# A change to a kernel

A Trainium2 kernel in raw Bass. Each change is traced through the code before it is run; then its result is given, and at the end why.

## The inputs

From the reference program:

~~~python
kernel_name = 'mk_gnn_resnorm_d2_gnn_r8_2a0757'
~~~

The reference program's inputs, by name, type and shape:

~~~text
x: float32 [12500, 128]
src: int32 [200000]
dst: int32 [200000]
edge_attr_128: float32 [200000, 128]
L0_gnn_W_l: float32 [128, 128]
L0_gnn_W_r: float32 [128, 128]
L0_gnn_att: float32 [4, 32]
L0_gnn_bias: float32 [128]
L0_gnn_ln_gamma: float32 [128]
L0_gnn_ln_beta: float32 [128]
L1_gnn_W1: float32 [128, 128]
L1_gnn_b1: float32 [128]
L1_gnn_W2: float32 [128, 128]
L1_gnn_b2: float32 [128]
~~~

## The kernel

This version passes the check below. Parts that the changes do not touch are left out, as marked.

~~~python
from contextlib import ExitStack
import concourse.bass as bass
from concourse import mybir
F32 = mybir.dt.float32
I32 = mybir.dt.int32
ALU = mybir.AluOpType
ACT = mybir.ActivationFunctionType
AX = mybir.AxisListType
P = 128
D = 128
H = 4
C = D // H
T = 8
G = P * T
U = 4
UP = 10
R = 5
HC = C + 1
WC = H * HC + H
NA = 48
DW = D + H
PITCH = 144
BIG = 2.0 ** 112
GAT_SLOPE, MLP_SLOPE, EPS = 0.2, 0.01, 1e-5
SOFT_LINKS = 5
EXTRA = 0
LAST = 2
REAL = 12500
SPAN = 2 * P
LAG = 1
BACK = 3
AHEAD = 1
class Group:
    def __init__(self, j, c, u=U):
        self.j, self.c, self.u = j, c, u
    def __add__(self, n):
        return Group(self.j, self.c + n, self.u)
    def times(self, a, b=0):
        return a * self.c + b if self.j is None else self.j * (self.u * a) + (a * self.c + b)
    def use(self, a, b, ring=U):
        at = a * (self.c // ring) + b
        return at if self.j is None else self.j * (a * (self.u // ring)) + at
    def at_least(self, n):
        return self.j is not None or self.c >= n
# ... lines 45 to 54 left out
def sweep(eng, groups, step, ends=None, layer=0, back=1):
# ... lines 56 to 67 left out
def walk(eng, tag, groups, step, back, extra=0, wants=()):
# ... lines 69 to 95 left out
def wait_alone(eng, waits, sem, value):
    eng.wait_ge(sem, value)
    eng.sem_inc(waits, 1)
class Chain:
    def __init__(self, eng, sem):
        self.eng, self.sem, self.base, self.n = eng, sem, 0, 0
    def at(self, base, n=0):
        self.base, self.n = base, n
    def mark(self, ins):
        self.n += 1
        ins.then_inc(self.sem, 1)
    def link(self, ins):
        self.mark(ins)
        self.eng.wait_ge(self.sem, self.base + self.n)
def build(nc, a, out, edges, groups, blocks):
# ... lines 111 to 116 left out
    with ctx:
# ... lines 118 to 123 left out
        sums_table = nc.dram_tensor("sums_table", (nodes + P, WC), F32, kind="Internal").ap()
        e_table = nc.dram_tensor("e_table", (nodes, H), F32, kind="Internal").ap()
        x1_table = nc.dram_tensor("x1_table", (nodes, D), F32, kind="Internal").ap()
        rows = [sb(f"rows{s}", [P, T, PITCH]) for s in range(U)]
        ident = sb("ident", [P, P])
# ... lines 129 to 138 left out
        bias, gamma, beta, b2 = (sb(n, [P, D]) for n in ("bias", "gamma", "beta", "b2"))
# ... lines 140 to 150 left out
        spots = groups // U + LAST
        homes = sb("homes", [1, spots + 2], I32)
# ... lines 153 to 167 left out
        logits, fwd, run = (sb(n, [P, H * T]) for n in ("logits", "fwd", "run"))
# ... lines 169 to 194 left out
        pool_waits, pe_waits, v_waits, sp_waits, act_waits = (
            nc.alloc_semaphore(n) for n in ("pool_waits", "pe_waits", "v_waits", "sp_waits", "act_waits"))
        sems = {}
        def S(name):
            if name not in sems:
                sems[name] = nc.alloc_semaphore(name)
            return sems[name]
        def end_phase(*kept):
            ending = [n for n in sems if n not in kept]
            nc.clear_and_free_semaphores([sems[n] for n in ending])
            nc.all_engine_barrier()
            for n in ending:
                del sems[n]
# ... lines 208 to 228 left out
        def heads_of(t):
            return t.rearrange("p b (h c) -> p b h c", h=H)
        def two(t):
            return t[:, :].unsqueeze(1).to_broadcast([P, 2, D])
# ... lines 233 to 237 left out
                def load(q):
                    if q.at_least(2 * R):
                        sp.wait_ge(S("x_taken"), q.times(1, 1 - 2 * R))
                    s = q.c % (2 * R)
                    sp.dma_start(ring_x[s], x_pair[q.times(1)]).then_inc(S(f"x_in{s}"), 16)
# ... lines 243 to 256 left out
            def _(pool):
                pool.memset(ident[:, :], 0.0).then_inc(S("ident0"), 1)
                pool.wait_ge(S("ident0"), 1)
                pool.affine_select(out=ident[:, :], in_=ident[:, :], compare_op=ALU.not_equal, fill=1.0,
                                   base=0, pattern=[[-1, P]], channel_multiplier=1).then_inc(S("ident_ready"), 1)
                pool.iota(iota_i[:, :], pattern=[[1, P]], base=0, channel_multiplier=0).then_inc(S("iota_ready"), 1)
                pool.iota(ids_i[:, :], pattern=[[P, blocks]], base=0, channel_multiplier=1)\
                    .then_inc(S("iota_ready"), 1)
                def add_linear(q):
                    pool.wait_ge(S("self_summed"), q.times(1, 1))
                    e_of = e_self_pair[:, q.times(1)]
                    pool.tensor_tensor(e_of, e_of, ring_w[q.c % R][:, :, D:DW], ALU.add).then_inc(S("e_made"), 1)
                node_loop(pool, pairs, [(add_linear, 0)])
# ... lines 270 to 340 left out
                def link(ins):
                    nonlocal done
                    done += 1
                    ins.then_inc(S("node_chain"), 1)
                    v.wait_ge(S("node_chain"), done)
# ... lines 346 to 416 left out
        SET = 1864
        room = sums[:, :, :].rearrange("p b k -> p (b k)")
        msets = room[:, 3 * groups * T:3 * groups * T + (1 + LAST) * SET].rearrange("p (f w) -> p f w", w=SET)
        at_x, at_xl, at_sums, at_pair, at_tmp, at_stat = 0, 256, 520, 792, 808, 816
        at_agg, at_self, at_norm, at_out = 840, 1096, 1352, 1608
        def piece(k, at, width=2 * D):
            return msets[:, k, at:at + width]
        def in_two(t):
            return t.rearrange("p (b d) -> p b d", b=2)
        def sums_of(k0, k1):
            return msets[:, k0:k1, at_sums:at_sums + 2 * WC].rearrange("p f (b k) -> p f b k", b=2)
        def pair_of_weights(k0, k1):
            return msets[:, k0:k1, at_pair:at_pair + 4 * H].rearrange("p f (k b) -> p f k b", k=2)
        flat_h = [t[:, :, :].rearrange("p t d -> p (t d)") for t in ph]
        sum_bank = [flat_h[1][:, 0:2 * D], flat_h[1][:, 0:2 * D], flat_h[0][:, 0:2 * D], pT1[:, 0:2 * D]]
        out_of_bank = [flat_h[1][:, 512:512 + 2 * D], flat_h[1][:, 512:512 + 2 * D], flat_h[0][:, 512:512 + 2 * D], pT2[:, 0:2 * D]]
        def at_rows(table, eng, start, width):
            at = eng.snap(start, min_val=0, max_val=nodes - SPAN)
            return bass.AP(table.tensor, at * width, [[2 * width, P], [1, 2 * width]])
        def load_rows(eng, start, k, landed):
            for at, table, width in ((at_x, a["x"], D), (at_xl, xl_table, DW), (at_pair + 2 * H, e_table, H)):
                eng.dma_start(piece(k, at, 2 * width), at_rows(table, eng, start, width)).then_inc(S(landed), 16)
        def stats_at(k0, k1):
            return msets[:, k0:k1, at_stat:at_stat + 24].rearrange("p f (b s) -> p f b s", b=2)
        def merge_phase(g):
# ... lines 442 to 460 stand in the diff
            sp.dma_start(dst_near[s][:, :], bass.AP(a["dst"].tensor, g.times(G), [[T, P], [1, T + 2]]))\
              .then_inc(S(f"near_in0{s}"), 16)
            sp.dma_start(dst_row[s][:, 0:G + 2], bass.AP(a["dst"].tensor, g.times(G), [[0, P], [1, G + 2]]))\
# ... lines 464 to 469 left out
        with nc.Block() as block:
            @block.sync
            def _(sp):
                base, n, n_more, home = (sp.alloc_register(r) for r in ("sp_base", "sp_n", "sp_n_more", "sp_home"))
# ... lines 474 to 477 left out
                def step(g, near):
                    if g.j is None and g.c >= groups:
                        return
                    if merge_phase(g) == 3:
# ... lines 482 to 484 left out
                        wait_alone(sp, sp_waits, S("m_residual"), m.times(1, 1))
# ... lines 486 to 488 left out
                    span = near(g)
# ... lines 490 to 500 left out
                last_homes = [sp.alloc_register(f"sp_home{k}") for k in range(LAST)]
# ... lines 502 to 509 left out
            def _(pool):
                with pool.Fori(0, groups // U) as j:
                    for s in range(U):
                        wait_alone(pool, pool_waits, S(f"src_in0{s}"), j * 16 + 16)
                        wait_alone(pool, pool_waits, S(f"rows_free0{s}"), j + 1)
                        for t in range(T):
                            pool.indirect_dma_start(rows[s][:, t, 0:DW], None, xl_table[:, :],
                                                    bass.IndirectOffsetOnAxis(ap=src_idx[s][:, t:t + 1], axis=0))\
                                .then_inc(S(f"gathered0{s}"), 16)
            @block.tensor
            def _(pe):
# ... lines 521 to 528 left out
                pe.sem_inc(S("m_residual"), 1)
# ... lines 530 to 556 left out
                def attend(g):
# ... lines 558 to 560 left out
                    for t in range(T):
                        if t % 4 == 0:
                            pe.wait_ge(S("relu_ready"), g.times(2, 1 + t // 4))
                        ins = pe.matmul(out_t[:, t, :], relu_h[0][:, t, :], att_heads[:, :], start=(t == 0), stop=(t == T - 1))
# ... lines 565 to 569 left out
                def sum_up(g, span):
                    w = wmsg[g.c % 2]
                    def visit(k):
                        pe.reg_add(n_win, n_win, 1)
                        for t in range(T):
                            ins = pe.matmul(pA[k][:, 0:WC], edge_of[k][:, t, :], w[:, t, :],
                                            start=(t == 0), stop=(t == T - 1))
                        return ins
                    def further():
                        pe.reg_add(n_sum, n_sum, 1)
                        wait_alone(pe, pe_waits, S("edge_more_made"), count(n_sum))
                        visit(1).then_inc(S("edge_more_used"), 1)
                        wait_alone(pe, pe_waits, S("edge_more_used"), count(n_sum) + 1)
                        pe.sem_inc(S("summed"), 1)
                        wait_alone(pe, pe_waits, S("win_ready"), count(n_win))
                    further_windows(pe, n, span, further)
                    pe.wait_ge(S("edge_of_made"), g.times(1, 1))
                    ins = visit(0)
                    if not (g.j is None and g.c + 2 >= groups):
                        ins = turn_pens(g + 2)
                    ins.then_inc(S("summed"), 1)
                def pick_last(g):
# ... lines 592 to 612 stand in the diff
                def step(g, near):
                    more = not (g.j is None and g.c >= groups)
                    beyond = not (g.j is None and g.c + 1 >= groups)
# ... lines 616 to 622 left out
                    if more:
# ... lines 624 to 626 left out
                        pe.transpose(pT1[0:H, P:2 * P], run_h[:, :, 0], ident[:, :]).then_inc(S("ends_across"), 1)
                    if beyond:
                        targets(g + 1, near(g + 1))
                    if more:
                        wait_alone(pe, pe_waits, S("carry_ready"), g.times(1, 1))
# ... lines 632 to 642 left out
                    if g.at_least(1):
                        pick_last(g + -1)
# ... lines 645 to 660 stand in the diff
                act.reg_mov(n_win, 0)
                act.reg_mov(n_out, 0)
                count = lambda r: act.snap(r, min_val=1, max_val=1 << 20)
                home = act.alloc_register("act_home")
                act.sem_inc(S("x1_out"), 16)
# ... lines 666 to 704 stand in the diff
                   .then_inc(S("win_out"), 16)
                def relu(g):
                    for half, k in enumerate(range(0, T, 4)):
                        h = ph[0][:, k:k + 4, :]
                        act.wait_ge(S("h_ready"), g.times(2, half + 1))
                        act.activation(relu_h[0][:, k:k + 4, :], h, ACT.Relu, scale=1.0 - GAT_SLOPE)\
# ... lines 711 to 714 left out
                def keep(g, span, between):
                    def visit(k):
                        act.reg_add(n_win, n_win, 1)
                        act.reg_add(n_out, n_out, 16)
                        act.wait_ge(S("summed"), count(n_win))
                        act.wait_ge(S("win_out"), count(n_out))
                        act.activation(win[:, :], pA[k][:, 0:WC], ACT.Copy).then_inc(S("win_ready"), 1)
                        if k == 0 and not (g.j is None and g.c + 2 >= groups):
                            take_pens()
                        if merge_phase(g + 1) == 1:
                            wait_alone(act, act_waits, S("m_sums_in"), merge_of(g + 1).times(16, 16))
                        act.wait_ge(S("win_ready"), count(n_win))
                        at = act.snap(node, min_val=0, max_val=nodes - 1)
# ... lines 728 to 754 left out
                def node_one_hot(g):
                    of = node_of[g.c % 2][:, :]
                    act.wait_ge(S("distance_made"), g.times(1, 1))
                    act.activation(of, of, ACT.Relu, scale=-1.0, bias=one[:, :]).then_inc(S("node_of_made"), 1)
                def step(g, near):
# ... lines 760 to 776 left out
                    def exp_now():
                        if not (g.j is None and g.c >= groups):
                            exponentials(g)
# ... lines 780 to 788 stand in the diff
                        exp_now()
                        act.wait_ge(S("first_turned"), 2)
# ... lines 791 to 793 left out
                        enlarge(g + 2)
                    if merge_phase(g) == 4:
# ... lines 796 to 835 stand in the diff
                    "v_n", "v_n_hide", "v_n_hide_link", "v_n_sum", "v_n_sum_link"))
                for r in (n_hide, n_hide_link, n_sum, n_sum_link):
                    v.reg_mov(r, 0)
                count = lambda r: v.snap(r, min_val=1, max_val=1 << 20)
                for s in range(U):
                    v.sem_inc(S(f"rows_free0{s}"), 1)
                v.sem_inc(S("dst_taken0"), U)
                v.sem_inc(S("src_taken0"), U)
# ... lines 844 to 851 left out
                def further_one_hots(g, span):
                    s = g.c % U
                    first, ids = first_node[:, s:s + 1], dst_row[s][:, 1:1 + G].rearrange("n (p t) -> n p t", t=T)
                    def further():
                        v.reg_add(n_hide, n_hide, 1)
                        wait_alone(v, v_waits, S("node_of_made"), g.times(1, 1))
                        wait_alone(v, v_waits, S("node_more_used"), count(n_hide))
                        v.tensor_scalar(first, first, float(P), None, ALU.add).then_inc(S("more_chain"), 1)
# ... lines 860 to 909 left out
                def edge_one_hot(g, span):
# ... lines 911 to 914 left out
                    one_hot = lambda k: v.tensor_tensor(edge_of[k][:, :, :], dst_rel[:, :].unsqueeze(2).to_broadcast([P, T, P]),
                                                        near_row.unsqueeze(1).to_broadcast([P, T, P]), ALU.is_equal)
                    def further():
                        v.reg_add(n_sum, n_sum, 1)
                        wait_alone(v, v_waits, S("edge_more_used"), count(n_sum))
                        one_hot(1).then_inc(S("edge_more_made"), 1)
                        wait_alone(v, v_waits, S("edge_more_made"), count(n_sum))
                        v.tensor_scalar(dst_rel[:, :], dst_rel[:, :], -float(P), None, ALU.add)\
                         .then_inc(S("rel_chain"), 1)
                        wait_alone(v, v_waits, S("rel_chain"), count(n_sum))
                    further_windows(v, n, span, further)
                    one_hot(0).then_inc(S("edge_of_made"), 1)
                def shift(g):
# ... lines 928 to 935 left out
                    v.tensor_tensor(w[:, :, H * HC:WC], top[:, :, :].rearrange("p h t -> p t h"),
                                    is_last[g.c % 2][:, :].unsqueeze(2).to_broadcast([P, T, H]), ALU.mult)
                    v.tensor_tensor(shifted[:, :, T], from_f[:, :, 0], top[:, :, 0], ALU.subtract)
                    v.tensor_tensor(shifted[:, :, 0:T], by_head(logit), top[:, :, :], ALU.subtract)\
                     .then_inc(S("shifted_ready"), 1)
# ... lines 941 to 1038 stand in the diff
                def step(g, near):
                    last = g + -1
                    more = not (g.j is None and g.c >= groups)
# ... lines 1042 to 1074 left out
                    if phase == 1:
                        merge_weigh(m, 0, 1)
                    if phase == 2:
                        merge_root(m, 0, 1, "m_a")
# ... lines 1079 to 1092 stand in the diff
                        links[0] += 1
# ... lines 1094 to 1114 stand in the diff
        rel_all = rooms[:, 2 * groups * T:3 * groups * T].rearrange("p (g t) -> p g t", t=T)
        by_tile = [t[:, :].rearrange("p (t n) -> p t n", t=T) for t in node_of]
        edge_buf = [edge_of[0][:, :, :], edge_of[1][:, :, :], by_tile[0], by_tile[1]]
# ... lines 1118 to 1126 left out
        left = starts[:, windows:windows + 2]
        def in_range(g, n):
            return g.j is not None or 0 <= g.c < n
        with nc.Block() as block:
            @block.sync
            def _(sp):
                sp.dma_start(dst_all, bass.AP(a["dst"].tensor, 1, [[T, P], [G, groups], [1, T]])).then_inc(S("dsts_in"), 16)
                def rows_of(start):
                    at = sp.snap(start, min_val=0, max_val=nodes - P)
                    return bass.AP(x1_table.tensor, at * D, [[D, P], [1, D]])
                def load(g, parts=P):
                    s = g.c % U
                    sp.wait_ge(S("neigh_summed"), g.times(1, 1))
                    if g.at_least(BACK):
                        sp.dma_start(src_idx[s][:, :], bass.AP(a["src"].tensor, g.times(G), [[T, P], [1, T]]))\
                          .then_inc(S(f"src_in1{s}"), 16)
                    src = bass.AP(a["edge_attr"].tensor, g.times(G * D), [[T * D, parts], [1, T * D]])
                    sp.dma_start(attr[s][0:parts].rearrange("p t d -> p (t d)"), src).then_inc(S(f"attr_in{s}"), 16)
# ... lines 1145 to 1158 left out
            def _(pool):
                with pool.Fori(0, groups // U) as j:
                    for s in range(U):
                        wait_alone(pool, pool_waits, S(f"src_in1{s}"), j * 16 + 16)
                        for t in range(T):
                            pool.indirect_dma_start(rows[s][:, t, 0:D], None, x1_table[:, :],
                                                    bass.IndirectOffsetOnAxis(ap=src_idx[s][:, t:t + 1], axis=0))\
                                .then_inc(S(f"gathered1{s}"), 16)
            @block.tensor
            def _(pe):
# ... lines 1169 to 1171 left out
                def visit(bank, s, one_hot):
                    for k, m in enumerate((attr[s], rows[s][:, :, 0:D])):
                        for t in range(T):
                            ins = pe.matmul(bank, m[:, t, :], one_hot[:, t, :], start=(k == 0 and t == 0),
# ... lines 1176 to 1377 left out
    groups = -(-edges // (U * G)) * U
# ... lines 1379 to 1387 left out
    for name, of in (("W_l", "L0_gnn_W_l"), ("W_r", "L0_gnn_W_r"), ("bias", "L0_gnn_bias"), ("gamma", "L0_gnn_ln_gamma"),
                     ("beta", "L0_gnn_ln_beta"), ("W1", "L1_gnn_W1"), ("b1", "L1_gnn_b1"), ("W2", "L1_gnn_W2"),
                     ("b2", "L1_gnn_b2")):
# ... lines 1391 to 1398 left out
~~~

## The check

Each version is built for the chip and then run in the instruction-level simulator with its race detector on. The run must end, and the outputs must be finite and agree with the reference within bounds. A version can fail by a data race, a semaphore race, a deadlock, NaN or inf, wrong values, a read of memory that it has not written, or a refusal by the build. The simulator fills memory that was never written with NaN and refuses most reads of bytes that still belong to an earlier tile.

## Change 1, to the kernel above

~~~diff
--- before.py
+++ after.py
@@ -442,19 +442,104 @@
             return 0 if not g.at_least(1) else (g.c - 1) % U + 1
         def merge_of(g):
             return Group(g.j, (g.c - 1) // U, 1)
-        final = Group(None, groups // U, 1)
+        act_last = []
         neigh_t = xr[:, :, :].rearrange("p b d -> p (b d)")
         clear = -(-((blocks + 1) * P) // (groups // U))
-        def left_over(eng, tag, body, left, size):
-            span = [eng.alloc_register(f"{tag}_start"), eng.alloc_register(f"{tag}_count")]
+        def left_over(eng, tag, body, left, size, span=None):
             n, n16 = eng.alloc_register(f"{tag}_n"), eng.alloc_register(f"{tag}_n16")
-            eng.load(span, left)
+            if span is None:
+                span = [eng.alloc_register(f"{tag}_start"), eng.alloc_register(f"{tag}_count")]
+                eng.load(span, left)
             eng.reg_mov(n16, 16)
             def one_window():
                 body(span[0], lambda: eng.snap(n, min_val=1, max_val=1 << 20), lambda: eng.snap(n16, min_val=1, max_val=1 << 20))
                 eng.reg_add(span[0], span[0], size)
                 eng.reg_add(n16, n16, 16)
             further_windows(eng, n, span, one_window)
+        def add_up(pe, bank, parts):
+            for k, part in enumerate(parts):
+                ins = pe.matmul(bank, ident[:, :], part, start=(k == 0), stop=(k == len(parts) - 1))
+            return ins
+        def combine(pe, k):
+            return add_up(pe, in_two(sum_bank[k]), [in_two(piece(k, at_x)), two(bias), in_two(piece(k, at_agg)),
+                                                in_two(piece(k, at_self))])
+        def residual(pe, k):
+            return add_up(pe, in_two(out_of_bank[k]), [in_two(piece(k, at_x)), two(beta), in_two(piece(k, at_norm))])
+        def load_sums(act, start, k, landed):
+            act.dma_start(piece(k, at_sums, 2 * WC), at_rows(sums_table, act, start, WC)).then_inc(S(landed), 16)
+        def raise_pair(act, k0, k1):
+            both = msets[:, k0:k1, at_pair:at_pair + 4 * H]
+            return act.activation(both, both, ACT.Exp)
+        def scaled(act, k, of, bank):
+            st = piece(k, at_stat, 24).rearrange("p (b s) -> p b s", b=2)
+            for b in range(2):
+                ins = act.activation(in_two(of)[:, b, :], in_two(bank)[:, b, :], ACT.Identity,
+                                     bias=st[:, b, 10:11], scale=st[:, b, 9:10])
+            return ins
+        def guess(act, k0, k1, tag, n):
+            st = stats_at(k0, k1)
+            act.wait_ge(S(f"{tag}_var_eps"), n)
+            act.activation(st[:, :, :, 11], st[:, :, :, 8], ACT.Ln).then_inc(S(f"{tag}_log"), 1)
+            act.wait_ge(S(f"{tag}_log"), n)
+            act.activation(st[:, :, :, 9], st[:, :, :, 11], ACT.Exp, scale=-0.5).then_inc(S(f"{tag}_guess"), 1)
+        def weights_in(v, k0, k1, link):
+            su, pair = sums_of(k0, k1), pair_of_weights(k0, k1)
+            n = k1 - k0
+            den = su[:, :, :, 0:H * HC].rearrange("p f b (h k) -> p f b h k", k=HC)[:, :, :, :, C]
+            by_node = lambda t: t.rearrange("p f (b h) -> p f b h", b=2)
+            tmp, own, self_ = msets[:, k0:k1, at_tmp:at_tmp + 2 * H], pair[:, :, 0, :], pair[:, :, 1, :]
+            link(v.tensor_scalar(by_node(tmp), den, 0.0, -BIG, ALU.is_le, ALU.mult))
+            link(v.tensor_tensor(by_node(own), su[:, :, :, H * HC:WC], by_node(tmp), ALU.add))
+            link(v.tensor_tensor(tmp, own, self_, ALU.max))
+            return v.tensor_tensor(pair, pair, tmp.unsqueeze(2).to_broadcast([P, n, 2, 2 * H]), ALU.subtract)
+        def weights_out(v, k0, k1, link):
+            su, pair = sums_of(k0, k1), pair_of_weights(k0, k1)
+            n = k1 - k0
+            den = su[:, :, :, 0:H * HC].rearrange("p f b (h k) -> p f b h k", k=HC)[:, :, :, :, C]
+            by_node = lambda t: t.rearrange("p f (b h) -> p f b h", b=2)
+            tmp, own, self_ = msets[:, k0:k1, at_tmp:at_tmp + 2 * H], pair[:, :, 0, :], pair[:, :, 1, :]
+            link(v.tensor_tensor(by_node(tmp), den, by_node(own), ALU.mult))
+            link(v.tensor_tensor(tmp, tmp, self_, ALU.add))
+            link(v.reciprocal(tmp, tmp))
+            link(v.tensor_tensor(pair, pair, tmp.unsqueeze(2).to_broadcast([P, n, 2, 2 * H]), ALU.mult))
+        def weighted(v, k):
+            pair = pair_of_weights(k, k + 1)
+            spread = lambda i: pair[:, 0, i, :].rearrange("p (b h) -> p b h", b=2).unsqueeze(3).to_broadcast([P, 2, H, C])
+            num = sums_of(k, k + 1)[:, 0, :, 0:H * HC].rearrange("p b (h k) -> p b h k", k=HC)[:, :, :, 0:C]
+            v.tensor_tensor(heads_of(in_two(piece(k, at_agg))), num, spread(0), ALU.mult)
+            own = piece(k, at_xl, 2 * DW).rearrange("p (b d) -> p b d", b=2)[:, :, 0:D]
+            return v.tensor_tensor(heads_of(in_two(piece(k, at_self))), heads_of(own), spread(1), ALU.mult)
+        def stats_of(v, k, bank):
+            st = piece(k, at_stat, 24).rearrange("p (b s) -> p b s", b=2)
+            for b in range(2):
+                ins = v.bn_stats(st[:, b, 0:6], in_two(bank)[:, b, :])
+            return ins
+        def variances(v, k0, k1, tag, n):
+            wait_alone(v, v_waits, S(f"{tag}_stats"), n)
+            for k in range(k0, k1):
+                st = piece(k, at_stat, 24).rearrange("p (b s) -> p b s", b=2)
+                for b in range(2):
+                    ins = v.bn_aggr(st[:, b, 6:8], st[:, b, 0:6])
+            ins.then_inc(S(f"{tag}_var"), 1)
+            st = stats_at(k0, k1)
+            v.wait_ge(S(f"{tag}_var"), n)
+            v.tensor_scalar(st[:, :, :, 8], st[:, :, :, 7], EPS, None, ALU.add).then_inc(S(f"{tag}_var_eps"), 1)
+        def statistics(v, k, bank, tag, n):
+            stats_of(v, k, bank).then_inc(S(f"{tag}_stats"), 1)
+            variances(v, k, k + 1, tag, n)
+        def refine(v, k0, k1, tag, n):
+            st = stats_at(k0, k1)
+            guess, square = st[:, :, :, 9], st[:, :, :, 11]
+            v.wait_ge(S(f"{tag}_guess"), n)
+            v.tensor_tensor(square, guess, guess, ALU.mult).then_inc(S(f"{tag}_square"), 1)
+            v.wait_ge(S(f"{tag}_square"), n)
+            v.scalar_tensor_tensor(square, square, -0.5, st[:, :, :, 8], ALU.mult, ALU.mult).then_inc(S(f"{tag}_error"), 1)
+            v.wait_ge(S(f"{tag}_error"), n)
+            v.scalar_tensor_tensor(guess, square, 1.5, guess, ALU.add, ALU.mult).then_inc(S(f"{tag}_root"), 1)
+            v.wait_ge(S(f"{tag}_root"), n)
+            return v.scalar_tensor_tensor(st[:, :, :, 10], st[:, :, :, 6], -1.0, guess, ALU.mult, ALU.mult)
+        def by_gamma(v, k):
+            return v.tensor_tensor(in_two(piece(k, at_norm)), in_two(sum_bank[k]), two(gamma), ALU.mult)
         def load_group(sp, g):
             s = g.c % U
             sp.wait_ge(S("dst_taken0"), g.times(1, 1))
@@ -592,21 +677,12 @@
                     wait_alone(pe, pe_waits, S("win_ready"), count(n_win))
                     pe.matmul(pick, last_node[:, g.c % U:g.c % U + 1], win[:, :], start=True, stop=True)\
                       .then_inc(S("picked"), 1)
-                def add_up(bank, parts):
-                    for k, part in enumerate(parts):
-                        ins = pe.matmul(bank, ident[:, :], part, start=(k == 0), stop=(k == len(parts) - 1))
-                    return ins
-                def combine(k):
-                    return add_up(in_two(sum_bank[k]), [in_two(piece(k, at_x)), two(bias), in_two(piece(k, at_agg)),
-                                                        in_two(piece(k, at_self))])
-                def residual(k):
-                    return add_up(in_two(out_of_bank[k]), [in_two(piece(k, at_x)), two(beta), in_two(piece(k, at_norm))])
-                def merge_combine(m, k, f=0):
-                    pe.wait_ge(S("m_agg"), m.times(1, 1 + f))
-                    combine(k).then_inc(S("m_added"), 1)
-                def merge_residual(m, k, f=0):
-                    pe.wait_ge(S("m_gamma"), m.times(1, 1 + f))
-                    residual(k).then_inc(S("m_residual"), 1)
+                def merge_combine(m, k):
+                    pe.wait_ge(S("m_agg"), m.times(1, 1))
+                    combine(pe, k).then_inc(S("m_added"), 1)
+                def merge_residual(m, k):
+                    pe.wait_ge(S("m_gamma"), m.times(1, 1))
+                    residual(pe, k).then_inc(S("m_residual"), 1)
                 for _ in range(24):
                     pe.matmul(pA[0][:, 0:P], ident[:, :], ident[:, :], start=True, stop=True)
                 pe.matmul(pA[1][:, 256:512], ident[:, :], w_lr[:, 0:256], start=True, stop=True)
@@ -645,16 +721,6 @@
                     if merge_phase(g) == 3:
                         merge_residual(merge_of(g), 0)
                 sweep(pe, groups, step, spans)
-                for f in range(LAST):
-                    merge_combine(final, 1 + f, f)
-                for f in range(LAST):
-                    merge_residual(final, 1 + f, f)
-                def rest_products(start, n, n16):
-                    wait_alone(pe, pe_waits, S("rest_agg"), n())
-                    combine(0).then_inc(S("rest_added"), 1)
-                    wait_alone(pe, pe_waits, S("rest_gamma"), n())
-                    residual(0).then_inc(S("rest_residual"), 1)
-                left_over(pe, "pe0l", rest_products, homes[:, spots:spots + 2], SPAN)
             @block.scalar
             def _(act):
                 n, n_win, n_out, node = (act.alloc_register(r) for r in ("act_n", "act_n_win", "act_n_out", "act_node"))
@@ -666,39 +732,22 @@
                 act.load([home], homes[0:1, 0:1])
                 act.dma_start(e_table.rearrange("(q p b) h -> p q (b h)", p=P, b=2),
                               e_self[:, :, :].rearrange("p (q b) h -> p q (b h)", b=2)).then_inc(S("e_out"), 16)
-                def load_sums(start, k, landed):
-                    act.dma_start(piece(k, at_sums, 2 * WC), at_rows(sums_table, act, start, WC)).then_inc(S(landed), 16)
                 def merge_load(m):
                     wait_alone(act, act_waits, S("win_out"), count(n_out) + 16)
-                    load_sums(home, 0, "m_sums_in")
+                    load_sums(act, home, 0, "m_sums_in")
                 def next_home(m):
                     act.load([home], homes[0:1, bass.ds(m.times(1, 1), 1)])
-                def raise_pair(k0, k1):
-                    both = msets[:, k0:k1, at_pair:at_pair + 4 * H]
-                    return act.activation(both, both, ACT.Exp)
                 def merge_exp(m, k0, k1):
                     act.wait_ge(S("m_exp_in"), m.times(1, 1))
-                    raise_pair(k0, k1).then_inc(S("m_exp"), 1)
-                def scaled(k, of, bank):
-                    st = piece(k, at_stat, 24).rearrange("p (b s) -> p b s", b=2)
-                    for b in range(2):
-                        ins = act.activation(in_two(of)[:, b, :], in_two(bank)[:, b, :], ACT.Identity,
-                                             bias=st[:, b, 10:11], scale=st[:, b, 9:10])
-                    return ins
-                def guess(k0, k1, tag, n):
-                    st = stats_at(k0, k1)
-                    act.wait_ge(S(f"{tag}_var_eps"), n)
-                    act.activation(st[:, :, :, 11], st[:, :, :, 8], ACT.Ln).then_inc(S(f"{tag}_log"), 1)
-                    act.wait_ge(S(f"{tag}_log"), n)
-                    act.activation(st[:, :, :, 9], st[:, :, :, 11], ACT.Exp, scale=-0.5).then_inc(S(f"{tag}_guess"), 1)
+                    raise_pair(act, k0, k1).then_inc(S("m_exp"), 1)
                 def merge_scale(m, k):
                     act.wait_ge(S("m_a_offset"), m.times(1, 1))
-                    scaled(k, sum_bank[k], sum_bank[k]).then_inc(S("m_a_normed"), 1)
-                def merge_out(m, k, start, f=0):
+                    scaled(act, k, sum_bank[k], sum_bank[k]).then_inc(S("m_a_normed"), 1)
+                def merge_out(m, k, start):
                     act.wait_ge(S("m_b_offset"), m.times(1, 1))
-                    act.wait_ge(S("x1_out"), m.times(16, 16 + 16 * f))
-                    scaled(k, piece(k, at_out), out_of_bank[k]).then_inc(S("m_b_normed"), 1)
-                    wait_alone(act, act_waits, S("m_b_normed"), m.times(1, 1 + f))
+                    act.wait_ge(S("x1_out"), m.times(16, 16))
+                    scaled(act, k, piece(k, at_out), out_of_bank[k]).then_inc(S("m_b_normed"), 1)
+                    wait_alone(act, act_waits, S("m_b_normed"), m.times(1, 1))
                     act.dma_start(at_rows(x1_table, act, start, D), piece(k, at_out)).then_inc(S("x1_out"), 16)
                 zeros = bass.AP(sums_table.tensor, 0, [[WC, P], [P * WC, blocks + 1], [1, WC]])
                 act.dma_start(zeros, win[:, :].unsqueeze(1).to_broadcast([P, blocks + 1, WC]))\
@@ -780,9 +829,9 @@
                         if merge_phase(g) == 1:
                             merge_exp(merge_of(g), 0, 1)
                         if merge_phase(g) == 2:
-                            guess(0, 1, "m_a", merge_of(g).times(1, 1))
+                            guess(act, 0, 1, "m_a", merge_of(g).times(1, 1))
                         if merge_phase(g) == 4:
-                            guess(0, 1, "m_b", merge_of(g).times(1, 1))
+                            guess(act, 0, 1, "m_b", merge_of(g).times(1, 1))
                     if g.at_least(1):
                         keep(g + -1, near(g + -1), exp_now)
                     else:
@@ -796,40 +845,12 @@
                         merge_out(merge_of(g), 0, home)
                         next_home(merge_of(g))
                 sweep(act, groups, step, spans)
-                last_homes = [act.alloc_register(f"act_home{k}") for k in range(LAST)]
+                last_homes = act_last[:] = [act.alloc_register(f"act_home{k}") for k in range(LAST)]
                 act.load(last_homes, homes[0:1, spots - LAST:spots])
                 act.reg_add(n_out, n_out, 16)
                 wait_alone(act, act_waits, S("win_out"), count(n_out))
                 for f in range(LAST):
-                    load_sums(last_homes[f], 1 + f, "m_sums_in")
-                merge_exp(final, 1, 1 + LAST)
-                guess(1, 1 + LAST, "m_a", final.times(1, 1))
-                for f in range(LAST):
-                    merge_scale(final, 1 + f)
-                guess(1, 1 + LAST, "m_b", final.times(1, 1))
-                for f in range(LAST):
-                    merge_out(final, 1 + f, last_homes[f], f)
-                wait_alone(act, act_waits, S("x1_out"), 16 * spots + 16)
-                n64 = act.alloc_register("act_n64")
-                act.reg_mov(n64, 64)
-                def rest_scales(start, n, n16):
-                    load_rows(act, start, 0, "rest_rows_in")
-                    load_sums(start, 0, "rest_rows_in")
-                    wait_alone(act, act_waits, S("rest_rows_in"), act.snap(n64, min_val=64, max_val=1 << 20))
-                    act.reg_add(n64, n64, 64)
-                    act.sem_inc(S("rest_ready"), 1)
-                    wait_alone(act, act_waits, S("rest_exp_in"), n())
-                    raise_pair(0, 1).then_inc(S("rest_exp"), 1)
-                    guess(0, 1, "rest_a", n())
-                    wait_alone(act, act_waits, S("rest_a_offset"), n())
-                    scaled(0, sum_bank[0], sum_bank[0]).then_inc(S("rest_a_normed"), 1)
-                    guess(0, 1, "rest_b", n())
-                    wait_alone(act, act_waits, S("rest_b_offset"), n())
-                    scaled(0, piece(0, at_out), out_of_bank[0]).then_inc(S("rest_b_normed"), 1)
-                    wait_alone(act, act_waits, S("rest_b_normed"), n())
-                    act.dma_start(at_rows(x1_table, act, start, D), piece(0, at_out)).then_inc(S("rest_out"), 16)
-                    wait_alone(act, act_waits, S("rest_out"), n16())
-                left_over(act, "act0l", rest_scales, homes[:, spots:spots + 2], SPAN)
+                    load_sums(act, last_homes[f], 1 + f, "last_sums_in")
             @block.vector
             def _(v):
                 n, n_hide, n_hide_link, n_sum, n_sum_link = (v.alloc_register(r) for r in (
@@ -941,98 +962,28 @@
                     wait_alone(v, v_waits, S("shifted_ready"), g.times(1, 1))
                     assert soft.n == SOFT_LINKS
                 merging = Chain(v, S("merge_chain"))
-                def weights_in(k0, k1, link):
-                    su, pair = sums_of(k0, k1), pair_of_weights(k0, k1)
-                    n = k1 - k0
-                    den = su[:, :, :, 0:H * HC].rearrange("p f b (h k) -> p f b h k", k=HC)[:, :, :, :, C]
-                    by_node = lambda t: t.rearrange("p f (b h) -> p f b h", b=2)
-                    tmp, own, self_ = msets[:, k0:k1, at_tmp:at_tmp + 2 * H], pair[:, :, 0, :], pair[:, :, 1, :]
-                    link(v.tensor_scalar(by_node(tmp), den, 0.0, -BIG, ALU.is_le, ALU.mult))
-                    link(v.tensor_tensor(by_node(own), su[:, :, :, H * HC:WC], by_node(tmp), ALU.add))
-                    link(v.tensor_tensor(tmp, own, self_, ALU.max))
-                    return v.tensor_tensor(pair, pair, tmp.unsqueeze(2).to_broadcast([P, n, 2, 2 * H]), ALU.subtract)
-                def weights_out(k0, k1, link):
-                    su, pair = sums_of(k0, k1), pair_of_weights(k0, k1)
-                    n = k1 - k0
-                    den = su[:, :, :, 0:H * HC].rearrange("p f b (h k) -> p f b h k", k=HC)[:, :, :, :, C]
-                    by_node = lambda t: t.rearrange("p f (b h) -> p f b h", b=2)
-                    tmp, own, self_ = msets[:, k0:k1, at_tmp:at_tmp + 2 * H], pair[:, :, 0, :], pair[:, :, 1, :]
-                    link(v.tensor_tensor(by_node(tmp), den, by_node(own), ALU.mult))
-                    link(v.tensor_tensor(tmp, tmp, self_, ALU.add))
-                    link(v.reciprocal(tmp, tmp))
-                    link(v.tensor_tensor(pair, pair, tmp.unsqueeze(2).to_broadcast([P, n, 2, 2 * H]), ALU.mult))
-                def weighted(k):
-                    pair = pair_of_weights(k, k + 1)
-                    spread = lambda i: pair[:, 0, i, :].rearrange("p (b h) -> p b h", b=2).unsqueeze(3).to_broadcast([P, 2, H, C])
-                    num = sums_of(k, k + 1)[:, 0, :, 0:H * HC].rearrange("p b (h k) -> p b h k", k=HC)[:, :, :, 0:C]
-                    v.tensor_tensor(heads_of(in_two(piece(k, at_agg))), num, spread(0), ALU.mult)
-                    own = piece(k, at_xl, 2 * DW).rearrange("p (b d) -> p b d", b=2)[:, :, 0:D]
-                    return v.tensor_tensor(heads_of(in_two(piece(k, at_self))), heads_of(own), spread(1), ALU.mult)
-                def stats_of(k, bank):
-                    st = piece(k, at_stat, 24).rearrange("p (b s) -> p b s", b=2)
-                    for b in range(2):
-                        ins = v.bn_stats(st[:, b, 0:6], in_two(bank)[:, b, :])
-                    return ins
-                def variances(k0, k1, tag, n):
-                    wait_alone(v, v_waits, S(f"{tag}_stats"), n)
-                    for k in range(k0, k1):
-                        st = piece(k, at_stat, 24).rearrange("p (b s) -> p b s", b=2)
-                        for b in range(2):
-                            ins = v.bn_aggr(st[:, b, 6:8], st[:, b, 0:6])
-                    ins.then_inc(S(f"{tag}_var"), 1)
-                    st = stats_at(k0, k1)
-                    v.wait_ge(S(f"{tag}_var"), n)
-                    v.tensor_scalar(st[:, :, :, 8], st[:, :, :, 7], EPS, None, ALU.add).then_inc(S(f"{tag}_var_eps"), 1)
-                def statistics(k, bank, tag, n):
-                    stats_of(k, bank).then_inc(S(f"{tag}_stats"), 1)
-                    variances(k, k + 1, tag, n)
-                def refine(k0, k1, tag, n):
-                    st = stats_at(k0, k1)
-                    guess, square = st[:, :, :, 9], st[:, :, :, 11]
-                    v.wait_ge(S(f"{tag}_guess"), n)
-                    v.tensor_tensor(square, guess, guess, ALU.mult).then_inc(S(f"{tag}_square"), 1)
-                    v.wait_ge(S(f"{tag}_square"), n)
-                    v.scalar_tensor_tensor(square, square, -0.5, st[:, :, :, 8], ALU.mult, ALU.mult).then_inc(S(f"{tag}_error"), 1)
-                    v.wait_ge(S(f"{tag}_error"), n)
-                    v.scalar_tensor_tensor(guess, square, 1.5, guess, ALU.add, ALU.mult).then_inc(S(f"{tag}_root"), 1)
-                    v.wait_ge(S(f"{tag}_root"), n)
-                    return v.scalar_tensor_tensor(st[:, :, :, 10], st[:, :, :, 6], -1.0, guess, ALU.mult, ALU.mult)
-                def by_gamma(k):
-                    return v.tensor_tensor(in_two(piece(k, at_norm)), in_two(sum_bank[k]), two(gamma), ALU.mult)
                 def merge_in(m, k0, k1):
                     merging.at(m.times(7))
-                    if k0 == 0:
-                        wait_alone(v, v_waits, S("m_rows_in"), m.times(48, 48))
-                    else:
-                        v.wait_ge(S("last_rows_in"), 48 * LAST)
+                    wait_alone(v, v_waits, S("m_rows_in"), m.times(48, 48))
                     v.wait_ge(S("m_sums_in"), m.times(16, 16 * (k1 - k0)))
-                    weights_in(k0, k1, merging.link).then_inc(S("m_exp_in"), 1)
+                    weights_in(v, k0, k1, merging.link).then_inc(S("m_exp_in"), 1)
                 def merge_weigh(m, k0, k1):
                     merging.at(m.times(7), 3)
                     v.wait_ge(S("m_exp"), m.times(1, 1))
-                    weights_out(k0, k1, merging.link)
+                    weights_out(v, k0, k1, merging.link)
                     for k in range(k0, k1):
-                        weighted(k).then_inc(S("m_agg"), 1)
+                        weighted(v, k).then_inc(S("m_agg"), 1)
                 def merge_stats(m, k, tag):
                     if tag == "m_a":
                         v.wait_ge(S("m_added"), m.times(1, 1))
                     else:
                         v.wait_ge(S("m_residual"), m.times(1, 2))
-                    statistics(k, sum_bank[k] if tag == "m_a" else out_of_bank[k], tag, m.times(1, 1))
+                    statistics(v, k, sum_bank[k] if tag == "m_a" else out_of_bank[k], tag, m.times(1, 1))
                 def merge_root(m, k0, k1, tag):
-                    refine(k0, k1, tag, m.times(1, 1)).then_inc(S(f"{tag}_offset"), 1)
-                def last_stats(tag):
-                    for f in range(LAST):
-                        if tag == "m_a":
-                            v.wait_ge(S("m_added"), final.times(1, 1 + f))
-                        else:
-                            v.wait_ge(S("m_residual"), final.times(1, 2 + f))
-                        ins = stats_of(1 + f, sum_bank[1 + f] if tag == "m_a" else out_of_bank[1 + f])
-                    ins.then_inc(S(f"{tag}_stats"), 1)
-                    variances(1, 1 + LAST, tag, final.times(1, 1))
-                def merge_gamma(m, k, f=0):
-                    v.wait_ge(S("m_a_normed"), m.times(1, 1 + f))
-                    by_gamma(k).then_inc(S("m_gamma"), 1)
+                    refine(v, k0, k1, tag, m.times(1, 1)).then_inc(S(f"{tag}_offset"), 1)
+                def merge_gamma(m, k):
+                    v.wait_ge(S("m_a_normed"), m.times(1, 1))
+                    by_gamma(v, k).then_inc(S("m_gamma"), 1)
                 def clear_neighbours(m):
                     n = (blocks + 1) * P - m.c * clear if m.j is None else clear
                     v.tensor_copy(neigh_t[:, bass.ds(m.times(clear), min(n, clear))], zero[:, :].to_broadcast([P, min(n, clear)]))
@@ -1079,14 +1030,99 @@
                     if phase == 4:
                         merge_root(m, 0, 1, "m_b")
                 sweep(v, groups, step, spans)
-                merge_in(final, 1, 1 + LAST)
-                merge_weigh(final, 1, 1 + LAST)
-                last_stats("m_a")
-                merge_root(final, 1, 1 + LAST, "m_a")
+                v.wait_ge(S("last_rows_in"), 48 * LAST)
                 for f in range(LAST):
-                    merge_gamma(final, 1 + f, f)
-                last_stats("m_b")
-                merge_root(final, 1, 1 + LAST, "m_b")
+                    v.tensor_tensor(in_two(piece(1 + f, at_norm)), in_two(piece(1 + f, at_x)), two(bias), ALU.add)
+                for f in range(LAST):
+                    v.tensor_tensor(in_two(piece(1 + f, at_out)), in_two(piece(1 + f, at_x)), two(beta), ALU.add)
+        end_phase("last_rows_in", "last_sums_in", "x1_out", *[f"src_in1{s}" for s in range(BACK)])
+        def of_last(at):
+            return msets[:, 1:1 + LAST, at:at + 2 * D]
+        def last_pieces():
+            return [(1 + f, b) for f in range(LAST) for b in range(2)]
+        def stat_of(k, b):
+            return piece(k, at_stat, 24).rearrange("p (b s) -> p b s", b=2)[:, b, :]
+        def row_of(k, at, b):
+            return in_two(piece(k, at))[:, b, :]
+        with nc.Block() as block:
+            @block.tensor
+            def _(pe):
+                def rest_products(start, n, n16):
+                    wait_alone(pe, pe_waits, S("rest_agg"), n())
+                    combine(pe, 0).then_inc(S("rest_added"), 1)
+                    wait_alone(pe, pe_waits, S("rest_gamma"), n())
+                    residual(pe, 0).then_inc(S("rest_residual"), 1)
+                left_over(pe, "pe0l", rest_products, homes[:, spots:spots + 2], SPAN)
+            @block.scalar
+            def _(act):
+                span = [act.alloc_register(f"act0l_{n}") for n in ("start", "count")]
+                act.load(span, homes[:, spots:spots + 2])
+                act.wait_ge(S("last_exp_in"), 1)
+                raise_pair(act, 1, 1 + LAST).then_inc(S("last_exp"), 1)
+                guess(act, 1, 1 + LAST, "last_a", 1)
+                guess(act, 1, 1 + LAST, "last_b", 1)
+                for f in range(LAST):
+                    wait_alone(act, act_waits, S("last_made"), 1 + f)
+                    wait_alone(act, act_waits, S("x1_out"), 16 * (spots - LAST + 1 + f))
+                    act.dma_start(at_rows(x1_table, act, act_last[f], D), piece(1 + f, at_out)).then_inc(S("x1_out"), 16)
+                wait_alone(act, act_waits, S("x1_out"), 16 * spots + 16)
+                n64 = act.alloc_register("act_n64")
+                act.reg_mov(n64, 64)
+                def rest_scales(start, n, n16):
+                    load_rows(act, start, 0, "rest_rows_in")
+                    load_sums(act, start, 0, "rest_rows_in")
+                    wait_alone(act, act_waits, S("rest_rows_in"), act.snap(n64, min_val=64, max_val=1 << 20))
+                    act.reg_add(n64, n64, 64)
+                    act.sem_inc(S("rest_ready"), 1)
+                    wait_alone(act, act_waits, S("rest_exp_in"), n())
+                    raise_pair(act, 0, 1).then_inc(S("rest_exp"), 1)
+                    guess(act, 0, 1, "rest_a", n())
+                    wait_alone(act, act_waits, S("rest_a_offset"), n())
+                    scaled(act, 0, sum_bank[0], sum_bank[0]).then_inc(S("rest_a_normed"), 1)
+                    guess(act, 0, 1, "rest_b", n())
+                    wait_alone(act, act_waits, S("rest_b_offset"), n())
+                    scaled(act, 0, piece(0, at_out), out_of_bank[0]).then_inc(S("rest_b_normed"), 1)
+                    wait_alone(act, act_waits, S("rest_b_normed"), n())
+                    act.dma_start(at_rows(x1_table, act, start, D), piece(0, at_out)).then_inc(S("rest_out"), 16)
+                    wait_alone(act, act_waits, S("rest_out"), n16())
+                left_over(act, "act0l", rest_scales, homes[:, spots:spots + 2], SPAN, span)
+            @block.vector
+            def _(v):
+                last = Chain(v, S("last_chain"))
+                def inverse_root(tag, after):
+                    for k, b in last_pieces():
+                        ins = v.bn_stats(stat_of(k, b)[:, 0:6], row_of(k, after, b))
+                    ins.then_inc(S(f"{tag}_stats"), 1)
+                    variances(v, 1, 1 + LAST, tag, 1)
+                    st = stats_at(1, 1 + LAST)
+                    v.wait_ge(S(f"{tag}_guess"), 1)
+                    last.link(v.tensor_tensor(st[:, :, :, 11], st[:, :, :, 9], st[:, :, :, 9], ALU.mult))
+                    last.link(v.scalar_tensor_tensor(st[:, :, :, 11], st[:, :, :, 11], -0.5, st[:, :, :, 8], ALU.mult, ALU.mult))
+                    last.link(v.scalar_tensor_tensor(st[:, :, :, 9], st[:, :, :, 11], 1.5, st[:, :, :, 9], ALU.add, ALU.mult))
+                v.wait_ge(S("last_sums_in"), 16 * LAST)
+                weights_in(v, 1, 1 + LAST, last.link).then_inc(S("last_exp_in"), 1)
+                v.wait_ge(S("last_exp"), 1)
+                weights_out(v, 1, 1 + LAST, last.link)
+                for k in range(1, LAST):
+                    weighted(v, k)
+                last.link(weighted(v, LAST))
+                last.link(v.tensor_tensor(of_last(at_agg), of_last(at_agg), of_last(at_self), ALU.add))
+                last.link(v.tensor_tensor(of_last(at_agg), of_last(at_agg), of_last(at_norm), ALU.add))
+                inverse_root("last_a", at_agg)
+                for k, b in last_pieces():
+                    ins = v.scalar_tensor_tensor(row_of(k, at_self, b), row_of(k, at_agg, b), stat_of(k, b)[:, 6:7],
+                                                 gamma[:, :], ALU.subtract, ALU.mult)
+                last.link(ins)
+                for k, b in last_pieces():
+                    ins = v.scalar_tensor_tensor(row_of(k, at_agg, b), row_of(k, at_self, b), stat_of(k, b)[:, 9:10],
+                                                 row_of(k, at_out, b), ALU.mult, ALU.add)
+                last.link(ins)
+                inverse_root("last_b", at_agg)
+                for k, b in last_pieces():
+                    ins = v.tensor_scalar(row_of(k, at_out, b), row_of(k, at_agg, b), stat_of(k, b)[:, 6:7],
+                                          stat_of(k, b)[:, 9:10], ALU.subtract, ALU.mult)
+                    if b == 1:
+                        ins.then_inc(S("last_made"), 1)
                 def rest_steps(start, n, n16):
                     links = [0]
                     def link(ins):
@@ -1094,21 +1130,20 @@
                         ins.then_inc(S(f"rest_link{links[0]}"), 1)
                         wait_alone(v, v_waits, S(f"rest_link{links[0]}"), n())
                     wait_alone(v, v_waits, S("rest_ready"), n())
-                    link(weights_in(0, 1, link))
+                    link(weights_in(v, 0, 1, link))
                     v.sem_inc(S("rest_exp_in"), 1)
                     wait_alone(v, v_waits, S("rest_exp"), n())
-                    weights_out(0, 1, link)
-                    weighted(0).then_inc(S("rest_agg"), 1)
+                    weights_out(v, 0, 1, link)
+                    weighted(v, 0).then_inc(S("rest_agg"), 1)
                     wait_alone(v, v_waits, S("rest_added"), n())
-                    statistics(0, sum_bank[0], "rest_a", n())
-                    refine(0, 1, "rest_a", n()).then_inc(S("rest_a_offset"), 1)
+                    statistics(v, 0, sum_bank[0], "rest_a", n())
+                    refine(v, 0, 1, "rest_a", n()).then_inc(S("rest_a_offset"), 1)
                     wait_alone(v, v_waits, S("rest_a_normed"), n())
-                    by_gamma(0).then_inc(S("rest_gamma"), 1)
+                    by_gamma(v, 0).then_inc(S("rest_gamma"), 1)
                     wait_alone(v, v_waits, S("rest_residual"), n())
-                    statistics(0, out_of_bank[0], "rest_b", n())
-                    refine(0, 1, "rest_b", n()).then_inc(S("rest_b_offset"), 1)
+                    statistics(v, 0, out_of_bank[0], "rest_b", n())
+                    refine(v, 0, 1, "rest_b", n()).then_inc(S("rest_b_offset"), 1)
                 left_over(v, "v0l", rest_steps, homes[:, spots:spots + 2], SPAN)
-        end_phase(*[f"src_in1{s}" for s in range(BACK)])
         stat = [sb(f"stat{s}", [P, 2, 12]) for s in range(R)]
         rooms = room
         dst_all = rooms[:, groups * T:2 * groups * T].bitcast(I32).rearrange("p (g t) -> p g t", t=T)
~~~

### Trace

1. The hunks in order.
   - Helper hunk: `final` goes and `act_last` arrives. `left_over` takes an optional `span`. `add_up`, `combine`, `residual`, `load_sums`, `raise_pair`, `scaled`, `guess`, `weights_in`, `weights_out`, `weighted`, `stats_of`, `variances`, `statistics`, `refine` and `by_gamma` move to build scope, with the engine as an argument.
   - Tensor hunks: the final `m_added`/`m_residual` work and `rest_products` leave the sweep's block.
   - Scalar hunks: `m_sums_in` becomes `last_sums_in` for sets 1 and 2; the final and rest parts leave.
   - Vector hunk: the final merge is replaced by two adds per set, into `at_norm` and `at_out`.
   - `end_phase` moves ahead of a new three-engine block, which holds a Vector/Scalar merge of the last two sets and then the rest windows.
   - The old `end_phase` after the rest work is removed.

2. Are the moved helpers closed over valid names? They use `msets`, `S`, `ident`, `bias`, `beta`, `gamma`, `v_waits` and `two`, all in build scope. In `refine` the local `guess` shadows the function only inside `refine`. Every printed call has the engine added, for example `weighted(v, k).then_inc(S("m_agg"), 1)`. The `rest_*` calls match as well.

3. Loop merges without the `f` arguments. `merge_out` now waits on `m.times(16, 16)`, the old value with f = 0; `merge_gamma`, `merge_combine` and `merge_residual` likewise. `merge_in` keeps the 48 and 16 counts. In-loop behaviour is unchanged.

4. `m_sums_in` versus `last_sums_in`. The loop issues one 16-increment per merge on the first. Two DMAs post 32 on the second, and `v.wait_ge(S("last_sums_in"), 16 * LAST)` waits for the full 32, so neither transfer can stand in for the other. The DMA page of the Trainium skill says only the full increment means that all data has landed, and this wait is the full total.

5. Are the sums loaded only after the window writes? Scalar still runs `wait_alone(act, act_waits, S("win_out"), count(n_out))` just before the two loads. Closed.

6. The preparatory adds on Vector. `v.wait_ge(S("last_rows_in"), 48 * LAST)` is 96: three tables, two sets, 16 each. The SP lines that issue these loads are left out; the old code waited for the same 96. The writes land at columns 1352 to 1608 and 1608 to 1864 of sets 1 and 2. The rows land at 0–256, 256–520 and 800–808, the sums at 520–792 (2 × 136). No overlap with a transfer in flight. The last column, 1864, equals `SET`, so there is no spill.

7. What does the moved `end_phase` clear? The kept names are `last_rows_in`, `last_sums_in`, `x1_out` and the early `src_in1` ones. `last_sums_in` may still serve transfers or waits, `x1_out` has the last loop store outstanding, and all three survive. `m_sums_in` now has only loop loads, each waited for by `merge_in`. `win_out` was waited for in full. The DMAs of the left-out lines had to be finished before the same clear earlier, and no removed wait named them: the removed waits were on `m_*`, `merge_chain`, `rest_*`, `x1_out` and `last_rows_in`.

8. `x1_out` values. It starts at 16 from `act.sem_inc`. Loop merges number `groups // U = spots - LAST`, so after them it is 16(spots − 1), that is 16(spots − LAST + 1). For f = 0 the wait is exactly that; for f = 1 it is one store more, 16·spots. The closing wait is 16·spots + 16, after both last stores. Stores to possibly overlapping rows stay serialized, and set 0's `at_out` is drained before rest work reuses it.

9. First part of the new merge. `weights_in` makes three links, `last_chain` 1 to 3; its subtract raises `last_exp_in` to 1. Scalar waits for 1, exponentiates both pairs, and raises `last_exp` to 1, for which Vector waits. `weights_out` makes links 4 to 7. `weighted(1)` runs, then the link on `weighted(2)` gives 8. The two wide adds are 9 and 10, each with its wait before the next reads.
   Is the unlinked `weighted(1)` a hazard? Vector is a strict FIFO in the skill's TensorE page, but its VectorE page warns that a same-engine read-after-write needs a semaphore. The waited-for increment here is on a later instruction of that FIFO, with a wait between producer and reader. Closed.

10. The value of `at_agg`: agg + self + (x + bias), the four terms of `combine`. `at_norm` was written in the previous block, with the block end and `end_phase`'s barrier between.

11. `inverse_root("last_a", at_agg)`. Four `bn_stats` run, the last raising `last_a_stats`. `variances` waits for 1, four `bn_aggr` fill columns 6:8, and a wait on `last_a_var` precedes column 8. Scalar's `guess` waits for `last_a_var_eps`, writes column 11, waits for its own log, writes column 9 and raises `last_a_guess`. Vector then does 11 = 9², 11 = −0.5·11·col8, 9 = (11 + 1.5)·9. These are links 11 to 13, one Newton step as in `refine`.
    Could the second `guess` meet the first one's users? It waits for `last_b_var_eps`, which Vector raises only after all links on columns 9 and 11. Vector rewrites column 8 after Scalar's first Ln, which preceded `last_a_guess`.

12. The affine passes: self = (agg − mean)·gamma; link. agg = self·root + `at_out`; link. `at_out` then holds x + beta, so this is x + beta + gamma·normed, as `residual` gave. The second statistics read the new agg, and the final `tensor_scalar` overwrites `at_out` only after the link that covers its readers. Pointer scalars are fp32 `[P, 1]`, two at most, of one dtype, which the scalar-operand rules allow. All operands start at partition 0 in SBUF.

13. Stores: `last_made` is 1 after set 1's b = 1 and 2 after set 2's. Scalar waits for 1 + f. FIFO order covers b = 0. `act_last` is filled when the scalar body of the sweep's block is built, before that of the new block uses it; the registers stay on the same engine.

14. Rest loop: Scalar loads `span` before its waits and passes it, so `left_over` allocates no duplicate names. PE, Scalar and Vector hand over as before, and set 0 is touched only after the closing `x1_out` wait.

15. Is the removed trailing `end_phase` a hole? The next block reads `x1_table` and reuses rooms. Stores are waited for by Scalar inside the block, and the old sequence cleared semaphores straight after a block, so it leaned on the block's end joining the engines. Uncleared `last_*` and `rest_*` names live on into layer 1. A reuse there would start from nonzero counts; those lines are mostly left out, and the printed layer-1 names do not collide.

16. Weighing. No fault was found in the printed lines: counts, chains and formulas agree. The riskiest new access is the store of `at_out` from Scalar, closed by `wait_alone(act, act_waits, S("last_made"), 1 + f)`. What remains is a name reuse in the left-out layer 1. The forecast is a pass.

Verdict before the run: it passes the check (chance of passing: 80 in 100).

### Result

The version passed the check. It also gave the right result on a Trainium2 chip.

## Why change 1 passed

A near version failed with a data race:

~~~text
RaceCondition: Single-core race (core 0)
WRITE(x1_table) without proper synchronization with prior op WRITE(x1_table) that updates x1_out to 816, but this WRITE only waited on x1_out >= 800. Both are SDMA packets (numbered per (queue, engine) ring, over the whole run, in the order their producers registered them): prior is packets on HWDGE queue of Activation (qActDynamicHW) engines 0,1,2,3,4,5,6,7,8,9,10,11,12,13,14,15 (#314 on engine 0); current is packets on HWDGE queue of Activation (qActDynamicHW) engines 0,1,2,3,4,5,6,7,8,9,10,11,12,13,14,15 (#315 on engine 0): the two DMAs spray these bytes over their engines differently (or t [cut]
[cut]
~~~

From that version to this one:

~~~diff
--- before.py
+++ after.py
@@ -1064,4 +1064,5 @@
                 for f in range(LAST):
                     wait_alone(act, act_waits, S("last_made"), 1 + f)
+                    wait_alone(act, act_waits, S("x1_out"), 16 * (spots - LAST + 1 + f))
                     act.dma_start(at_rows(x1_table, act, act_last[f], D), piece(1 + f, at_out)).then_inc(S("x1_out"), 16)
                 wait_alone(act, act_waits, S("x1_out"), 16 * spots + 16)
~~~

The change moves the last two `x1_table` stores out of `merge_out`. In the passing kernel they were protected there by `act.wait_ge(S("x1_out"), m.times(16, 16 + 16 * f))`. In the new block the f = 1 store needs a wait for the f = 0 store, and this line supplies it: `wait_alone(act, act_waits, S("x1_out"), 16 * (spots - LAST + 1 + f))`.

The near version lacks only that line. `x1_out` starts at 16 and the 49 loop stores lift it to 800, so the store that lifts it to 816 is the 50th. The message reports exactly that pair of values. The earlier op is therefore the f = 0 store and the later one the f = 1 store; the message does not name the lines. This makes `spots` 51, and the added waits are 800 and 816.

`last_made` does not order the f = 1 store after the f = 0 store. The rule is in the Trainium skill's DMA page: the writes of two DMAs through one queue are not ordered, and only the full semaphore count shows that the data landed. The message says that both sit on Activation's queue and that their bytes are spread differently over the engines, or that an alternative holds whose text is cut off. The start rows in `homes` are written in left-out lines; that they overlap comes from the message.

The trace in hindsight. The forecast was right. Step 8 decided it: 16 + 16(spots − 2) = 16(spots − 1), which is 800 at 51 spots, then 816, then a closing wait of 832. It also named the hazard, "possibly overlapping rows", that the near version's message confirms. Recounted: the links run 3, 7, 8, 10 and 13, and the columns end at 1864. Step 6 (the SP loads), step 7 (other DMAs before the clear) and step 15 (layer 1 names and the block's end) rested partly on left-out lines or inference. The pass settles those doubts for the simulator, and the correct chip result agrees.

To carry over. When stores to one DRAM table move out of a helper into a new block, check that each store still waits for the previous store's full semaphore count; a shared issuing queue does not order overlapping writes.
